# A change to a kernel

A Trainium2 kernel in raw Bass. Each change is traced through the code before it is run; then its result is given, and at the end why.

## The inputs

The reference program's inputs, by name, type and shape:

~~~text
x: float32 [1, 2048, 256]
ctx_1024: float32 [1, 1601, 256]
g_xattn: float32 [1]
g_ffn: float32 [1]
L0_xattn_Wq: float32 [256, 32]
L0_xattn_bq: float32 [32]
L0_xattn_Wk: float32 [256, 32]
L0_xattn_bk: float32 [32]
L0_xattn_Wv: float32 [256, 32]
L0_xattn_bv: float32 [32]
L0_xattn_Wo: float32 [32, 256]
L0_xattn_bo: float32 [256]
L0_ffn_router_w: float32 [256, 8]
L0_ffn_router_b: float32 [8]
L0_ffn_w1: float32 [8, 256, 1024]
L0_ffn_b1: float32 [8, 1024]
L0_ffn_w2: float32 [8, 1024, 256]
L0_ffn_b2: float32 [8, 256]
~~~

## The kernel

This version passes the check below. Parts that the changes do not touch are left out, as marked.

~~~python
from contextlib import ExitStack
import numpy as np
import concourse.bass as bass
from concourse import mybir
F32 = mybir.dt.float32
F32R = mybir.dt.float32r
BF16 = mybir.dt.bfloat16
U16 = mybir.dt.uint16
I32 = mybir.dt.int32
U32 = mybir.dt.uint32
ALU = mybir.AluOpType
ACT = mybir.ActivationFunctionType
AX = mybir.AxisListType
P = 128
S = 2048
D = 256
KEYS = 1601
NH = 8
HD = 4
E = 8
TOPK = 512
FF = 1024
EPS = 1e-5
SCALE = 1.0 / np.sqrt(np.float32(D / NH))
QT = S // P
NC = 4
CT = QT // NC
CW = CT * P
NKT = -(-KEYS // P)
FULLKT = KEYS // P
KREST = KEYS - FULLKT * P
HG = 4
NG = NH // HG
KB = [(0, 512), (512, 512), (1024, 512), (1536, KREST)]
NKB = len(KB) * NG
MAXW = 401
MAXSTEP = 400
QUARTERS = 4
UQ = 2
UW = UQ * P
PARTS = CT // UQ
PER_CHUNK = NG * PARTS
UNITS = NC * PER_CHUNK
TILES = UQ * 2 * QUARTERS
LEAD = 4
PROBS = 6
ROW_V = 28
KROW_M = 24
HALF_BITS = 15
DIGIT = 3
WAYS = 1 << DIGIT
STEPS = HALF_BITS // DIGIT
SPLIT_T = 8
BIG = 4096.0
KD = D // P
NF = FF // P
UP_BANKS = (3, 4, 7)
NT = TOPK // P
PAIRS = NF // 2
LAG = 2
STEPS_F = NF - LAG
DOWN = STEPS_F + NT
C_ID, C_LOW, C_GRP = 0, 128, 256
C_MASK = 384
C_HEAD = 389
C_PT = 391
C_ONE = C_PT + 2 * QT
C_ALL = C_ONE + 128
C_IOTA = C_ALL
C_END = C_IOTA + P
# ... lines 71 to 92 left out
def build(nc, x, ctxt, g_x, g_f, Wq, bq, Wk, bk, Wv, bv, Wo, bo, rw, rb, w1, b1, w2, b2, cf, cdigits, out, x2d):
# ... lines 94 to 101 left out
    with es:
        def sb(name, shape, dt=F32):
            return es.enter_context(nc.sbuf_tensor(name, shape, dt))
        def sem(name):
            return es.enter_context(nc.semaphore(name))
        cst = sb("cst", [P, C_END])
        digits = sb("digits", [P, STEPS, WAYS - 1, E])
        ident = cst[:, C_ID:C_ID + P]
        ident_bf = sb("ident_bf", [P, P], BF16)
# ... lines 111 to 116 left out
        lg = sb("lg", [P, QT, E])
        b1T = sb("b1T", [P, E * NF])
        b2b = sb("b2b", [P, E, D])
        w1raw = sb("w1raw", [P, KD, FF])
        w2raw = sb("w2raw", [P, NF, D])
        w1h = sb("w1h", [P, KD, FF], F32R)
        w1l = sb("w1l", [P, KD, FF], F32R)
        w2h = sb("w2h", [P, NF, D], F32R)
        w2l = sb("w2l", [P, NF, D], F32R)
        arena = ExitStack()
        def ar(name, shape, dt=F32):
            return arena.enter_context(nc.sbuf_tensor(name, shape, dt))
        kpad = ar("kpad", [P, NG, 2, KEYS], BF16)
        vp = ar("vp", [P, NKT, NG, HG, 32])
        qrows = ar("qrows", [P, NG, S], BF16)
# ... lines 132 to 142 left out
        on = ar("on", [P, CT, NG, HG, HD])
# ... lines 144 to 165 left out
        mhalfp = ar("mhalfp", [P, CT])
        b1_sb = ar("b1_sb", [E * NF, P])
        with nc.sbuf_tensor("ctx_sb", [P, NKT, D], F32) as ctx_sb, nc.sbuf_tensor("ctxT", [P, KD, KEYS], F32) as ctxT:
            pass
# ... lines 170 to 174 left out
        toks = sb("toks", [P, NT, D])
        tokh = sb("tokh", [P, KD, TOPK], F32R)
        tokl = sb("tokl", [P, KD, TOPK], F32R)
        hf = sb("hf", [P, 2, TOPK])
        h1h = sb("h1h", [P, NF, TOPK], F32R)
        h1l = sb("h1l", [P, NF, TOPK], F32R)
        onehot = sb("onehot", [P, P, QT], BF16)
        hit = sb("hit", [P, QT, NT], BF16)
# ... lines 183 to 185 left out
        pos_row = sb("pos_row", [P, E * QT], BF16)
        biased = sb("biased", [P, NT, D])
        eo = sb("eo", [P, NT, D])
        rmax = sb("rmax", [P, QT])
        rex = sb("rex", [P, QT, E])
        rsum = sb("rsum", [P, QT])
        score = sb("score", [P, E, QT])
        byt = sb("byt", [P, QT, E])
        bits = sb("bits", [P, 2, QT, E], I32)
        high = sb("high", [P, QT, E], U16)
        rest = sb("rest", [P, 2, QT, E])
        low = sb("low", [P, QT, E], U16)
        ge = sb("ge", [P, WAYS - 1, QT, E], BF16)
        cand = sb("cand", [P, WAYS - 1, E], U16)
        met = sb("met", [P, 2, WAYS, E])
        tops = sb("tops", [P, 2, E])
        gteq = sb("gteq", [P, 2, E * QT], BF16)
        onesw = sb("onesw", [P, 2 * E * QT])
        runs = sb("runs", [P, 2, E, QT])
        offs = sb("offs", [P, 2, E])
        posr = sb("posr", [P, 2, E * QT])
        res = sb("res", [P, E, QT])
        dat = sb("dat", [P, E, QT, 5], BF16)
        gsum = sb("gsum", [P, NT])
        gall = sb("gall", [P, E, NT])
        idx_new = sb("idx_new", [P, NT], U32)
        idx_get = sb("idx_get", [P, NT], U32)
        idx_mid = sb("idx_mid", [P, NT], U32)
        idx_put = sb("idx_put", [P, NT], U32)
        ps = es.enter_context(nc.psum_tensor("ps", [P, 8, 512], F32))
        PV, JOB = 7, 2
        CTX_BANKS = (0, 1, 3, 6)
        job = ps[:, JOB, :]
        s_cst, s_wts, s_gate, s_rwts, s_b1, s_b2 = [sem(n) for n in ("consts_in", "weights_in", "gates_in", "router_in", "b1_in", "b2_in")]
        s_x = [sem(f"x_in{c}") for c in range(NC)]
        s_ctx = [sem(f"ctx_in{c}") for c in range(4)]
        s_zero, s_wrep, s_tg, s_bob, s_bf = [sem(n) for n in ("zeroed", "weights_spread", "tanh_done", "bo_scaled", "consts_cast")]
        s_biasp, s_bias = sem("bias_psum"), sem("bias_ready")
        s_ct, s_ctt, s_ctt1 = sem("ctx_transposed"), sem("ctx_taken_low_half"), sem("ctx_taken_high_half")
        s_kp = sem("k_projected")
        s_v, s_vp = sem("v_transposed"), sem("v_ready")
        s_st1, s_mv1, s_ve1, s_rs1, s_xn = [sem(n) for n in ("ln1_stats", "ln1_mean_var", "ln1_var_eps", "ln1_rstd", "ln1_out")]
        s_st2, s_mv2, s_ve2, s_rs2, s_x2 = [sem(n) for n in ("ln2_stats", "ln2_mean_var", "ln2_var_eps", "ln2_rstd", "ln2_out")]
        s_xb = sem("x_plus_bo")
        s_T, s_Tt, s_Q = sem("xn_transposed"), sem("xn_taken"), sem("q_projected")
        s_xf, s_c1, s_t1, s_c2, s_rows, s_kpad0, s_kpad1 = [sem(n) for n in (
            "qk_biased", "qk_high", "qk_rest", "qk_middle", "qk_rows", "k_padded_group0", "k_padded_group1")]
        s_mm, s_mr, s_nm, s_mhi, s_mp, s_mpl, s_qf = [sem(n) for n in ("max_scores", "max_reduced", "max_negated", "max_high", "max_parts", "max_placed", "q_full")]
        s_sc, s_ex, s_pv, s_o = sem("scores"), sem("probs_ready"), sem("pv_done"), sem("o_taken")
        s_S, s_rec, s_on = sem("o_transposed"), sem("rowsum_inverse"), sem("o_normalised")
        s_N, s_Nt = sem("o_back"), sem("o_back_taken")
        s_W, s_x1, s_X, s_Xt, s_R, s_lg = [sem(n) for n in ("wo_done", "x1_ready", "x2_transposed", "x2T_taken", "router_done", "logits")]
        s_out1, s_x2st = sem("x1_stored"), sem("x2_stored")
        s_b1p, s_b1t = sem("b1_transposed"), sem("b1_ready")
        s_dve = sem("vector_chain")
        s_rd, s_re, s_cmp, s_tot, s_gteq, s_rank = [sem(n) for n in (
            "router_shifted", "router_exp", "compared", "expert_counts", "above_and_equal", "ranks")]
        s_iota = sem("iota_spread")
        s_score, s_dat = sem("router_scores"), sem("score_parts")
        s_gat = [sem(f"rows_gathered{t}") for t in range(NT)]
        s_oh, s_sl, s_slt, s_idx, s_idxt = [sem(n) for n in ("onehots", "slots", "slots_taken", "indices", "indices_taken")]
# ... lines 247 to 255 left out
        def kt_rows(kt):
            return P if kt < FULLKT else KREST
        def at_least(eng, s, n):
            if isinstance(n, int) and n <= 0:
                return
            eng.wait_ge(s, n)
        def apart(eng, s, n):
            at_least(eng, s, n)
            if not isinstance(n, int):
                eng.nop(nofuse=True)
        def unit(u):
            c, r = divmod(u, PER_CHUNK)
            return c, r // PARTS, r % PARTS, r
        def tiles_by(u, i):
            return min(TILES * UNITS, TILES * (u + 1) + TILES * (i + 1 + 2 * LEAD) // (2 * NKT))
        def act_bank(n):
            return n % 3
        def dve_bank(n):
            return 3 + 2 * (n % 2)
        def band(p):
            return slice(64 * p, 64 * p + 64)
        EARLY = tiles_by(0, -1) - TILES
        PLACE = 10
        O_THIS, O_LAST, BACK_AT, WO_AT = (2, 4), (0, 4), (0, 7), (0, 10)
        XN_AT, Q_AT = ((0, 9), (0, 11)), ((1, 3), (1, 6))
        X2_AT, ROUTER_AT = ((2, 6), (2, 8)), (2, 11)
        FIRST_VALUES, FIRST_KEYS, FIRST_QUERIES = (2, 6, 10, 13), (3, 7), 11
        BLOCKS = [("k", j, 0) for j in range(4)] + [("q", 0, 0)] + [("k", j, 1) for j in range(4)] + [("q", 0, 1)]
        def rows_of(c, g):
            return BLOCKS.index(("q", 0, g)) + 1 if c == 0 else NKB + NG * c + g + 1
        def split_rest(eng, op, n, half, w):
            apart(eng, s_rows, n)
            apart(eng, s_c1, n + 1)
            apart(eng, s_xf, n + 1)
            op.tensor_tensor(t1[:, 0:w], xf[:, half, 0:w], c1[:, 0:w], ALU.add).then_inc(s_t1, 1)
        def split_rows(eng, op, n, w, dst):
            apart(eng, s_c2, n + 1)
            op.tensor_tensor(dst, t1[:, 0:w], c2[:, 0:w], ALU.add).then_inc(s_rows, 1)
        @block.sync
        def _(sp):
            sp.sem_inc(s_x2st, 16)
            sp.dma_start(cst[:, :], cf).then_inc(s_cst, 16)
            for t, w in ((wk_sb, Wk), (wq_sb, Wq), (wv_sb, Wv)):
                sp.dma_start(t[:, :, :], w.rearrange("(k p) n -> p k n", p=P)).then_inc(s_wts, 16)
# ... lines 300 to 314 left out
            sp.dma_start(digits[:, :, :], cdigits).then_inc(s_rwts, 16)
            sp.dma_start(b1_sb[:, :], b1.rearrange("e (f p) -> (e f) p", p=P)).then_inc(s_b1, 16)
            sp.dma_start(b2b[:, :, :], b2.rearrange("e h -> (e h)").partition_broadcast(P)).then_inc(s_b2, 16)
            def load_w1(e, half):
                a = FF // 2 * half
                sp.dma_start(w1raw[:, :, a:a + FF // 2], w1_v[:, e, :, a:a + FF // 2]).then_inc(s_w1in[half], 16)
            def load_w2(e, half):
                a = NF // 2 * half
                sp.dma_start(w2raw[:, a:a + NF // 2, :], w2_v[:, e, a:a + NF // 2, :]).then_inc(s_w2in[half], 16)
            for half in range(2):
                load_w1(0, half)
# ... lines 326 to 346 left out
        def _(pool):
# ... lines 348 to 355 left out
            def rstd(c, mv, rs, s_mv, s_ve, s_rs):
                apart(pool, s_mv, c + 1)
                nc.gpsimd.tensor_scalar(rs[:, :], mv[:, :, 1], EPS, None, ALU.add).then_inc(s_ve, 1)
                apart(pool, s_ve, c + 1)
                nc.gpsimd.tensor_tensor(rs[:, :], rs[:, :], mhalfp[:, :], ALU.pow).then_inc(s_rs, 1)
            def add_bo(c):
                apart(pool, s_xn, c + 1)
                nc.gpsimd.tensor_tensor(xs[:, bass.ts(c, CT), :], xs[:, bass.ts(c, CT), :],
                                        bob[:, :].unsqueeze(1).to_broadcast([P, CT, D]), ALU.add).then_inc(s_xb, 1)
            rstd(0, mv1, rstd1, s_mv1, s_ve1, s_rs1)
            for b, (lo, w) in enumerate(KB):
# ... lines 367 to 374 left out
            def ln1_apply(c):
                at_least(pool, s_T, KD * c)
                pool.wait_ge(s_rs1, c + 1)
                for t in range(CT):
                    last = nc.gpsimd.tensor_scalar(xn[:, t, :], xs[:, CT * c + t, :], mv1[:, t, 0:1], rstd1[:, t:t + 1],
                                                   ALU.subtract, ALU.mult)
                last.then_inc(s_xn, 1)
            def ln2_apply(c):
                at_least(pool, s_X, KD * c)
                pool.wait_ge(s_x2st, 16 * (c + 1))
                pool.wait_ge(s_rs2, c + 1)
                for t in range(CT):
                    last = nc.gpsimd.tensor_scalar(x2[:, t, :], xs[:, CT * c + t, :], mv2[:, t, 0:1], rstd2[:, t:t + 1],
                                                   ALU.subtract, ALU.mult)
                last.then_inc(s_x2, 1)
# ... lines 390 to 416 left out
            def gather(e):
                pool.wait_ge(s_idx, e + 1)
                if e > 0:
                    pool.wait_ge(s_tr, KD * e)
                    nc.gpsimd.tensor_copy(idx_get[:, :], idx_new[:, :]).then_inc(s_ig, 1)
                    pool.wait_ge(s_ig, e)
                for t in range(NT):
                    nc.gpsimd.indirect_dma_start(
                        out=toks[:, t, :], out_offset=None, in_=x2d,
                        in_offset=bass.IndirectOffsetOnAxis(ap=idx_get[:, t:t + 1], axis=0)).then_inc(s_gat[t], 16)
            def keep_put(e):
                at_least(pool, s_put, 16 * NT * e)
                apart(pool, s_im, e + 1)
                nc.gpsimd.tensor_copy(idx_put[:, :], idx_mid[:, :]).then_inc(s_ip, 1)
                apart(pool, s_ip, e + 1)
            def keep_mid(e):
                for t in range(NT):
                    pool.wait_ge(s_gat[t], 16 * (e + 1))
                nc.gpsimd.tensor_copy(idx_mid[:, :], idx_get[:, :]).then_inc(s_im, 1)
                apart(pool, s_im, e + 1)
            def scatter(e):
                for t in range(NT):
                    apart(pool, s_eo, NT * e + t + 1)
                    nc.gpsimd.indirect_dma_start(
                        out=out_rows, out_offset=bass.IndirectOffsetOnAxis(ap=idx_put[:, t:t + 1], axis=0),
                        in_=eo[:, t, :], in_offset=None, compute_op=ALU.add).then_inc(s_put, 16)
# ... lines 443 to 463 left out
        def _(act):
            def take(dst, src, s):
                return nc.scalar.activation(dst, src, ACT.Copy).then_inc(s, 1)
            def qk_bias(n, half, kind, g, w, bank, s_ready, cnt_ready):
                col = NG * (kind == "k") + g
                bias = biasqk[:, col:col + 1]
                act.wait_ge(s_ready, cnt_ready)
                at_least(act, s_t1, n)
                if isinstance(n, int) and n < len(BLOCKS):
                    at_least(act, s_v, len([b for b in BLOCKS[:max(n - 1, 0)] if b[0] == "k"]))
                mask = C_MASK + 2 * (kind == "k")
                nc.scalar.activation(c1[:, 0:w], ps[:, bank, 0:w], ACT.Identity, bias=biasneg[:, col:col + 1],
                                     scale=cst[:, mask:mask + 1]).then_inc(s_c1, 1)
                nc.scalar.activation(xf[:, half, 0:w], ps[:, bank, 0:w], ACT.Identity, bias=bias).then_inc(s_xf, 1)
            def take_v(j, g, bank=PV):
                tiles, w = (4, P) if j < 3 else (1, KREST)
                if (j, g) == (0, 0):
                    act.wait_ge(s_zero, 4)
                act.wait_ge(s_v, 4 * g + j + 1)
                for t in range(tiles):
                    last = nc.scalar.activation(vp[0:w, 4 * j + t, g, :, 0:HD],
                                                ps[0:w, bank, P * t:P * t + P].rearrange("p (h r) -> p h r", h=HG)[:, :, ROW_V:], ACT.Copy)
                last.then_inc(s_vp, 1)
            def split_middle(n, kind, w):
                at_least(act, s_rows, n)
                act.wait_ge(s_t1, n + 1)
                mask = C_MASK + 2 * (kind == "k") + 1
                nc.scalar.activation(c2[:, 0:w], t1[:, 0:w], ACT.Copy, scale=cst[:, mask:mask + 1]).then_inc(s_c2, 1)
            act.wait_ge(s_cst, 16)
            nc.scalar.activation(ident_bf[:, :], ident, ACT.Copy).then_inc(s_bf, 1)
            for j in range(4):
                act.wait_ge(s_ct, KD * j + 1)
# ... lines 496 to 513 left out
            def pad_k1(j):
                lo, w = KB[j]
                act.wait_ge(s_rows, 5 + j + 1)
                for b in range(2):
                    last = nc.scalar.activation(kpad[:, 1, b, lo:lo + w], krows[:, j % 2, 0:w], ACT.Copy,
                                                scale=cst[:, C_HEAD + b:C_HEAD + b + 1])
                last.then_inc(s_kpad1, 1)
            taken = [0]
            def next_bank():
                taken[0] += 1
                return act_bank(taken[0] - 1)
# ... lines 525 to 534 left out
            def exp(u, kt, p):
                w = kt_rows(kt)
                step = NKT * u + kt
                act.wait_ge(s_sc, 2 * step + p + 1)
                if p == 0:
                    at_least(act, s_pv, step + 1 - PROBS)
                out_p = probs[0:w, step % PROBS, 2 * p:2 * p + 2, :].rearrange("p h q -> p (h q)")
                nc.scalar.activation(out_p, ps[0:w, next_bank(), :], ACT.Exp, scale=float(SCALE)).then_inc(s_ex, 1)
            def take_o(u):
                c, g, h, r = unit(u)
                act.wait_ge(s_pv, NKT * (u + 1))
                at_least(act, s_S, NG * (c - 1) + g + 1)
                take(osb[:, g, UW * h:UW * h + UW], ps[:, PV, 0:UW], s_o)
            def take_N(c, bank):
                act.wait_ge(s_N, c + 1)
                take(onT[:, :], ps[0:NH * HD, bank, :], s_Nt)
            def take_X(c, k, bank):
                act.wait_ge(s_X, KD * c + k + 1)
                take(x2T[:, k, :], ps[:, bank, :], s_Xt)
            def take_xn(c, k, bank):
                act.wait_ge(s_T, KD * c + k + 1)
                take(xnT[:, k, :], ps[:, bank, :], s_Tt)
# ... lines 557 to 576 left out
            def w1_high(e, pair):
                a = 2 * P * pair
                act.wait_ge(s_w1in[pair // 2], 16 * (e + 1))
                act.wait_ge(s_w1l, PAIRS * (e - 1) + pair + 1)
                take(w1h[:, :, a:a + 2 * P], w1raw[:, :, a:a + 2 * P], s_w1h)
# ... lines 582 to 587 left out
            def rows_high(e):
                for k in range(KD):
                    act.wait_ge(s_tr, KD * e + k + 1)
                    take(tokh[:, k, :], ps[:, 1 + k, :], s_th)
# ... lines 592 to 611 left out
        def _(dve):
            chain = [0]
            def link(ins):
                chain[0] += 1
                ins.then_inc(s_dve, 1)
                dve.wait_ge(s_dve, chain[0])
# ... lines 618 to 644 left out
            def ln_stats(c, src, st, s_st, ts=range(CT)):
                for t in ts:
                    last = nc.vector.bn_stats(st[:, t, :], src(t))
                if t == CT - 1:
                    last.then_inc(s_st, 1)
            def ln_aggr(c, st, mv, s_st, s_mv):
                apart(dve, s_st, c + 1)
                for t in range(CT):
                    last = nc.vector.bn_aggr(mv[:, t, :], st[:, t, :])
                last.then_inc(s_mv, 1)
            def ln_apply(c, src, dst, mv, rs, s_rs, s_done, ts):
                if 0 in ts:
                    dve.wait_ge(s_rs, c + 1)
                for t in ts:
                    last = nc.vector.tensor_scalar(dst[:, t, :], src(t), mv[:, t, 0:1], rs[:, t:t + 1], ALU.subtract, ALU.mult)
                if t == CT - 1:
                    last.then_inc(s_done, 1)
            def xs_tile(c):
                return lambda t: xs[:, bass.ds(CT * c + t, 1), :]
            def ln1_stats(c, ts=range(CT)):
                ln_stats(c, xs_tile(c), stats1, s_st1, ts)
            def ln1_aggr(c):
                ln_aggr(c, stats1, mv1, s_st1, s_mv1)
            def ln1_apply(c, ts=range(CT)):
                if 0 in ts:
                    at_least(dve, s_T, KD * c)
                ln_apply(c, xs_tile(c), xn, mv1, rstd1, s_rs1, s_xn, ts)
            def ln2_stats(c, ts=range(CT)):
                if 0 in ts:
                    apart(dve, s_x1, c + 1)
                ln_stats(c, xs_tile(c), stats2, s_st2, ts)
            def ln2_aggr(c):
                ln_aggr(c, stats2, mv2, s_st2, s_mv2)
            def ln2_apply(c, ts=range(CT)):
                if 0 in ts:
                    dve.wait_ge(s_x2st, 16 * (c + 1))
                ln_apply(c, xs_tile(c), x2, mv2, rstd2, s_rs2, s_x2, ts)
            FIRST2, LAST2 = range(0, CT // 2), range(CT // 2, CT)
            def split(n, half, w, mask, dst):
                split_rest(dve, nc.vector, n, half, w)
                dve.wait_ge(s_t1, n + 1)
                nc.vector.tensor_scalar(c2[:, 0:w], t1[:, 0:w], cst[:, C_MASK + mask + 1:C_MASK + mask + 2], None, ALU.mult).then_inc(s_c2, 1)
                split_rows(dve, nc.vector, n, w, dst)
            dve.wait_ge(s_x[0], 16)
            def take_ctx(j):
                w = KB[j][1]
                dve.wait_ge(s_ct, KD * j + 2)
                nc.vector.tensor_copy(ctxT[:, 1, 512 * j:512 * j + w], ps[:, CTX_BANKS[(KD * j + 1) % 4], 0:w]).then_inc(s_ctt1, 1)
# ... lines 693 to 709 left out
            def next_bank():
                taken[0] += 1
                return dve_bank(taken[0] - 1)
            def max_tile(n):
                u, j = divmod(n, TILES)
                t, a, kq = j // (2 * QUARTERS), j // QUARTERS % 2, j % QUARTERS
                dve.wait_ge(s_mm, n + 1)
                b = next_bank()
                nc.vector.tensor_reduce(mquart[:, t, a, :, kq], ps[:, b:b + 2, 0:MAXW], AX.X, ALU.max).then_inc(s_mr, 1)
                if j == TILES - 1:
                    max_parts(u)
            def max_parts(u):
                dve.wait_ge(s_mr, TILES * (u + 1))
                nc.vector.tensor_reduce(nmax[:, :, :].rearrange("p t (b a) -> p t a b", a=2), mquart[:, :, :, :, :], AX.X, ALU.max,
                                        negate=True).then_inc(s_nm, 1)
                dve.wait_ge(s_nm, u + 1)
                at_least(dve, s_mpl, u)
                nc.vector.tensor_copy(mparts[:, :, :, KROW_M], nmax[:, :, :]).then_inc(s_mhi, 1)
                dve.wait_ge(s_mhi, u + 1)
                nc.vector.tensor_tensor(mparts[:, :, :, KROW_M + 1], nmax[:, :, :], mparts[:, :, :, KROW_M], ALU.subtract).then_inc(s_mp, 1)
            def q_full(u):
                c, g, h, r = unit(u)
                dve.wait_ge(s_mpl, u + 1)
                at_least(dve, s_sc, 2 * NKT * (u + 1 - PER_CHUNK))
                a = CW * c + UW * h
                nc.vector.tensor_tensor(qfull[:, g, UW * h:UW * h + UW], ps[:, next_bank(), 0:UW], qrows[:, g, a:a + UW], ALU.add).then_inc(s_qf, 1)
            def normalise(c, g, bank):
                n = NG * c + g
                sums = ps[:, bank, :].rearrange("p (t h r) -> p t h r", t=CT, h=HG)
                dve.wait_ge(s_S, n + 1)
                nc.vector.reciprocal(rec[:, :, :], sums[:, :, :, HD]).then_inc(s_rec, 1)
                if g == 0:
                    at_least(dve, s_N, c)
                dve.wait_ge(s_rec, n + 1)
                nc.vector.tensor_tensor(on[:, :, g, :, :], sums[:, :, :, 0:HD],
                                        rec[:, :, :].unsqueeze(3).to_broadcast([P, CT, HG, HD]), ALU.mult).then_inc(s_on, 1)
            def residual(c, bank):
                dve.wait_ge(s_W, c + 1)
                dve.wait_ge(s_xb, c + 1)
                rows = xs[:, CT * c:CT * c + CT, :]
                nc.vector.scalar_tensor_tensor(rows, ps[:, bank:bank + 2, :].rearrange("p b (t d) -> p (b t) d", d=D), tg[:, 0:1], rows,
                                               ALU.mult, ALU.add).then_inc(s_x1, 1)
            def w1_low(e, pair):
                a = 2 * P * pair
                dve.wait_ge(s_w1h, PAIRS * e + pair + 1)
                nc.vector.tensor_tensor(w1l[:, :, a:a + 2 * P], w1raw[:, :, a:a + 2 * P],
                                        w1h[:, :, a:a + 2 * P].bitcast(F32), ALU.subtract).then_inc(s_w1l, 1)
            def w2_split(e, pair):
                f, n = 2 * pair, PAIRS * e + pair + 1
                dve.wait_ge(s_w2in[pair // 2], 16 * (e + 1))
                dve.wait_ge(s_dn, DOWN * (e - 1) + (DOWN if pair == PAIRS - 1 else f + 2))
                nc.vector.tensor_copy(w2h[:, f:f + 2, :], w2raw[:, f:f + 2, :]).then_inc(s_w2h, 1)
                dve.wait_ge(s_w2h, n)
                nc.vector.tensor_tensor(w2l[:, f:f + 2, :], w2raw[:, f:f + 2, :],
                                        w2h[:, f:f + 2, :].bitcast(F32), ALU.subtract).then_inc(s_w2l, 1)
            def take_L(c, bank):
                dve.wait_ge(s_R, c + 1)
                nc.vector.tensor_tensor(lg[:, CT * c:CT * c + CT, :], ps[:, bank, 0:CT * E].rearrange("p (t e) -> p t e", e=E),
                                        rbb[:, :].unsqueeze(1).to_broadcast([P, CT, E]), ALU.add).then_inc(s_lg, 1)
            dve.wait_ge(s_zero, 2)
            for n in range(TILES):
# ... lines 771 to 790 left out
                        normalise(c, 0, next_bank())
                    if c > 0 and (r, kt) == O_LAST:
                        normalise(c - 1, 1, next_bank())
                    if c > 0 and (r, kt) == WO_AT:
                        residual(c - 1, next_bank())
                    if c > 0 and r == 1 and kt == 1:
                        ln2_stats(c - 1, FIRST2)
                    if c > 0 and r == 1 and kt == 2:
                        ln2_stats(c - 1, LAST2)
                    if c > 0 and r == 1 and kt == 3:
                        ln2_aggr(c - 1)
                    if c > 0 and (r, kt) == ROUTER_AT:
                        take_L(c - 1, next_bank())
                    if c + 1 < NC and r == 0 and kt == 0:
                        dve.wait_ge(s_x[c + 1], 16)
                        ln1_stats(c + 1, FIRST2)
                    if c + 1 < NC and r == 0 and kt == 1:
                        ln1_stats(c + 1, LAST2)
                    if c + 1 < NC and r == 0 and kt == 2:
                        ln1_aggr(c + 1)
            c = NC - 1
            nc.vector.tensor_copy(low_bf[:, :], cst[:, C_LOW:C_LOW + P])
            nc.vector.tensor_copy(ones_bf[:, :], cst[:, C_ONE:C_ONE + P])
            nc.vector.tensor_copy(iota_b[:, :], cst[:, C_IOTA:C_IOTA + P])
            normalise(c, 1, 3)
            residual(c, 5)
            ln2_stats(c)
            ln2_aggr(c)
            ln2_apply(c)
            dve.wait_ge(s_b1p, 1)
            nc.vector.tensor_copy(b1T[:, :], ps[:, PV, 0:E * NF]).then_inc(s_b1t, 1)
            take_L(c, 2)
            dve.wait_ge(s_lg, NC)
            dve.wait_ge(s_out1, 16 * NC)
            dve.wait_ge(s_x2st, 16 * (NC + 1))
            link(nc.vector.tensor_reduce(rmax[:, :], lg[:, :, :], AX.X, ALU.max))
            nc.vector.tensor_tensor(rex[:, :, :], lg[:, :, :], rmax[:, :].unsqueeze(2).to_broadcast([P, QT, E]),
                                    ALU.subtract).then_inc(s_rd, 1)
            nc.vector.memset(met[:, 0, 0, :], 0.0)
            nc.vector.memset(onesw[:, :], 1.0)
            dve.wait_ge(s_re, 1)
            link(nc.vector.tensor_reduce(rsum[:, :], rex[:, :, :], AX.X, ALU.add))
            link(nc.vector.reciprocal(rsum[:, :], rsum[:, :]))
            link(nc.vector.tensor_tensor(byt[:, :, :], rex[:, :, :], rsum[:, :].unsqueeze(2).to_broadcast([P, QT, E]), ALU.mult))
            byt_bits = byt[:, :, :].bitcast(I32)
            link(nc.vector.tensor_scalar(bits[:, 0, :, :], byt_bits, HALF_BITS, None, ALU.logical_shift_right))
            link(nc.vector.tensor_copy(high[:, :, :], bits[:, 0, :, :]))
            def search_step(n, src, thr_to):
                m = met[:, n % 2, :, :]
                link(nc.vector.tensor_tensor(cand[:, :, :], digits[:, n % STEPS, :, :],
                                             m[:, 0, :].unsqueeze(1).to_broadcast([P, WAYS - 1, E]), ALU.add))
                for a, b in ((0, SPLIT_T), (SPLIT_T, QT)):
                    nc.vector.tensor_tensor(ge[:, :, a:b, :], src[:, a:b, :].unsqueeze(1).to_broadcast([P, WAYS - 1, b - a, E]),
                                            cand[:, :, :].unsqueeze(2).to_broadcast([P, WAYS - 1, b - a, E]), ALU.is_ge).then_inc(s_cmp, 1)
                beside_counts(n)
                dve.wait_ge(s_tot, n + 1)
                link(nc.vector.scalar_tensor_tensor(m[:, 1:, :], ps[:, 1, 0:(WAYS - 1) * E].rearrange("p (w e) -> p w e", e=E), float(TOPK),
                                                    cand[:, :, :], ALU.is_ge, ALU.mult))
                link(nc.vector.tensor_reduce(thr_to, m.rearrange("p w e -> p e w"), AX.X, ALU.max))
            def beside_counts(n):
                if n == 0:
# ... lines 852 to 854 left out
                if n == 2:
                    link(nc.vector.tensor_scalar(rest[:, 0, :, :], bits[:, 1, :, :], 1.0, None, ALU.add))
                if n == STEPS - 1:
                    link(nc.vector.memset(met[:, STEPS % 2, 0, :], 1.0))
                if n == STEPS:
                    nc.vector.tensor_copy(dat[:, :, :, 0:2], cst[:, C_PT:C_PT + 2 * QT].rearrange("p (t j) -> p t j", j=2)
                                          .unsqueeze(1).to_broadcast([P, E, QT, 2]))
                if n == STEPS + 1:
                    link(nc.vector.memset(onesw[:, :].rearrange("p (n t) -> p n t", t=QT)[:, :, 0], 0.0))
            for n in range(STEPS):
                search_step(n, high, met[:, (n + 1) % 2, 0, :] if n < STEPS - 1 else tops[:, 0, :])
            def by_t(a):
                return a.unsqueeze(1).to_broadcast([P, QT, E])
            link(nc.vector.tensor_tensor(rest[:, 1, :, :], high[:, :, :], by_t(tops[:, 0, :]), ALU.subtract))
            link(nc.vector.scalar_tensor_tensor(rest[:, 1, :, :].rearrange("p t e -> p (t e)"), rest[:, 1, :, :].rearrange("p t e -> p (t e)"),
                                                float(1 << 16), rest[:, 0, :, :].rearrange("p t e -> p (t e)"), ALU.mult, ALU.add))
            link(nc.vector.tensor_scalar(low[:, :, :], rest[:, 1, :, :], 0.0, 65535.0, ALU.max, ALU.min))
            for n in range(STEPS, 2 * STEPS):
                search_step(n, low, met[:, (n + 1) % 2, 0, :] if n < 2 * STEPS - 1 else tops[:, 1, :])
            for j, op in enumerate((ALU.is_gt, ALU.is_equal)):
                nc.vector.tensor_tensor(gteq[:, j, :].rearrange("p (e t) -> p t e", t=QT), low[:, :, :], by_t(tops[:, 1, :]), op).then_inc(s_gteq, 1)
# ... lines 876 to 881 left out
            link(nc.vector.tensor_tensor(runs[:, :, :, :].rearrange("p j e t -> p (j e) t"),
                                         runs[:, :, :, :].rearrange("p j e t -> p (j e) t"),
                                         offs[:, :, :].rearrange("p j e -> p (j e)").unsqueeze(2).to_broadcast([P, 2 * E, QT]), ALU.add))
            link(nc.vector.scalar_tensor_tensor(posr[:, :, :].rearrange("p j n -> p (j n)"), runs[:, :, :, :].rearrange("p j e t -> p (j e t)"),
                                                BIG + 1.0, ge_flat, ALU.subtract, ALU.mult))
# ... lines 887 to 891 left out
            def onehots(e, q):
                if q == 0:
                    at_least(dve, s_sl, e)
                a, n = NT * q, QT * e + NT * q
                nc.vector.tensor_tensor(onehot[:, :, a:a + NT], iota_x[:, :, a:a + NT],
                                        pos_row[:, n:n + NT].unsqueeze(1).to_broadcast([P, P, NT]), ALU.is_equal).then_inc(s_oh, 1)
            def hits(e):
                at_least(dve, s_sl, e)
                nc.vector.tensor_tensor(hit[:, :, :], pos_tile[:, QT * e:QT * e + QT].unsqueeze(2).to_broadcast([P, QT, NT]),
                                        iota_b[:, 0:NT].unsqueeze(1).to_broadcast([P, QT, NT]), ALU.is_equal).then_inc(s_hit, 1)
                dve.wait_ge(s_hit, e + 1)
                nc.vector.tensor_tensor(dat_hit[:, :, :, :], dat[:, e, :, :].unsqueeze(2).to_broadcast([P, QT, NT, 5]),
                                        hit[:, :, :].unsqueeze(3).to_broadcast([P, QT, NT, 5]), ALU.mult).then_inc(s_dh, 1)
            ch = chain[0]
            def slots(e):
                dve.wait_ge(s_sl, e + 1)
                got = ps[:, 0, 0:5 * NT].rearrange("p (t j) -> p t j", j=5)
                if e > 1:
                    dve.wait_ge(s_ig, e - 1)
                with nc.allow_low_precision(reason="the sum of two whole numbers below 2048 is exact"):
                    nc.vector.tensor_reduce((idx_get if e == 0 else idx_new)[:, :], got[:, :, 0:2], AX.X, ALU.add).then_inc(s_idx, 1)
                nc.vector.tensor_reduce(gsum[:, :], got[:, :, 2:5], AX.X, ALU.add).then_inc(s_slt, 1)
                dve.wait_ge(s_slt, e + 1)
                nc.vector.tensor_scalar(gall[:, e, :], gsum[:, :], tg[:, 1:2], None, ALU.mult)
            def rows_low(e):
                for k in range(KD):
                    dve.wait_ge(s_th, KD * e + k + 1)
                    nc.vector.tensor_tensor(tokl[:, k, :], ps[:, 1 + k, :], tokh[:, k, :].bitcast(F32), ALU.subtract).then_inc(s_tl, 1)
# ... lines 920 to 951 left out
        def _(pe):
# ... lines 953 to 957 left out
            def k_project(j, g, bank):
                lo, w = KB[j]
                pe.wait_ge(s_ctt, 4 if g else j + 1)
                pe.wait_ge(s_ctt1, 4 if g else j + 1)
                for k in range(KD):
                    last = mm(ps[:, bank, 0:w], wkr[:, k, g, :], ctxT[:, k, lo:lo + w], start=(k == 0), stop=(k == KD - 1))
                last.then_inc(s_kp, 1)
            def transpose_v(j, g, bank=PV):
                n = BLOCKS.index(("k", j, g))
                tiles, w = (4, P) if j < 3 else (1, KREST)
                pe.wait_ge(s_xf, n + 1)
                if g == 0:
                    at_least(pe, s_vp, j)
                for t in range(tiles):
                    last = nc.tensor.transpose(ps[0:w, bank, P * t:P * t + P], xf[:, n % 2, P * t:P * t + w], ident)
                last.then_inc(s_v, 1)
            def transpose_xn(c, k, bank):
                pe.wait_ge(s_xn, c + 1)
                for t in range(CT):
                    last = nc.tensor.transpose(ps[:, bank, P * t:P * t + P], xn[:, t, P * k:P * k + P], ident)
                last.then_inc(s_T, 1)
            def q_project(c, g, bank):
                pe.wait_ge(s_Tt, KD * (c + 1))
                for k in range(KD):
                    last = mm(ps[:, bank, :], wqr[:, k, g, :], xnT[:, k, :], start=(k == 0), stop=(k == KD - 1))
                last.then_inc(s_Q, 1)
# ... lines 984 to 1010 left out
            def next_act(reader):
                n = len(act_readers)
                if n >= 3:
                    pe.wait_ge(*act_readers[n - 3])
                act_readers.append(reader)
                return act_bank(n)
            def next_dve(reader):
                n = len(dve_readers)
                if n >= 2:
                    pe.wait_ge(*dve_readers[n - 2])
                dve_readers.append(reader)
                return dve_bank(n)
# ... lines 1023 to 1038 left out
            def place_max(u):
                pe.wait_ge(s_mp, u + 1)
                bank = next_dve((s_qf, u + 1))
                for t in range(UQ):
                    last = mm(ps[:, bank, P * t:P * t + P], mparts[:, t, :, :].rearrange("p h r -> p (h r)"), ident_bf[:, :], start=True, stop=True)
                last.then_inc(s_mpl, 1)
            def scores(u, kt, p):
                c, g, h, r = unit(u)
                w = kt_rows(kt)
                bank = next_act((s_ex, 2 * (NKT * u + kt) + p + 1))
                for b in range(2):
                    last = mm(ps[0:w, bank, UW * b:UW * b + UW], kpad[band(p), g, b, P * kt:P * kt + w],
                              qfull[band(p), g, UW * h:UW * h + UW], start=True, stop=True)
                last.then_inc(s_sc, 1)
            def pv(u, kt):
                c, g, h, r = unit(u)
                w = kt_rows(kt)
                step = NKT * u + kt
                pe.wait_ge(s_ex, 2 * (step + 1))
                if kt == 0:
                    at_least(pe, s_o, u)
                for hh in range(HG):
                    last = mm(ps[32 * hh:32 * hh + 32, PV, 0:UW], vp[0:w, kt, g, hh, :], probs[0:w, step % PROBS, hh, :],
                              start=(kt == 0), stop=(kt == NKT - 1))
                last.then_inc(s_pv, 1)
            def transpose_o(c, g, bank):
                pe.wait_ge(s_o, PER_CHUNK * c + PARTS * (g + 1))
                for t in range(CT):
                    last = nc.tensor.transpose(ps[:, bank, P * t:P * t + P], osb[:, g, P * t:P * t + P], ident)
                last.then_inc(s_S, 1)
            def transpose_back(c, bank):
                pe.wait_ge(s_on, NG * (c + 1))
                for t in range(CT):
                    last = nc.tensor.transpose(ps[0:NH * HD, bank, P * t:P * t + P],
                                               on[:, t, :, :, :].rearrange("p g h d -> p (g h d)"), ident)
                last.then_inc(s_N, 1)
            def wo(c, bank):
                pe.wait_ge(s_Nt, c + 1)
                for t in range(CT):
                    last = mm(ps[:, bank + t // 2, D * (t % 2):D * (t % 2) + D], onT[:, P * t:P * t + P], wo_sb[:, :], start=True, stop=True)
                last.then_inc(s_W, 1)
            def transpose_x2(c, k, bank):
                pe.wait_ge(s_x2, c + 1)
                for t in range(CT):
                    last = nc.tensor.transpose(ps[:, bank, P * t:P * t + P], x2[:, t, P * k:P * k + P], ident)
                last.then_inc(s_X, 1)
            def router(c, bank):
                pe.wait_ge(s_Xt, KD * (c + 1))
                for t in range(CT):
                    for k in range(KD):
                        last = mm(ps[:, bank, E * t:E * t + E], x2T[:, k, P * t:P * t + P], rw_sb[:, k, :], start=(k == 0), stop=(k == KD - 1))
                last.then_inc(s_R, 1)
            k_project(0, 1, next_act((s_xf, 6)))
# ... lines 1092 to 1111 left out
            for u in range(UNITS):
# ... lines 1113 to 1116 left out
                for kt in range(NKT):
# ... lines 1118 to 1124 left out
                        pv(u, kt - 2)
                    elif u > 0:
                        pv(u - 1, NKT - 2 + kt)
                    if kt == PLACE and u + 1 < UNITS:
                        place_max(u + 1)
                    if (r, kt) == O_THIS:
                        transpose_o(c, 0, next_dve((s_on, NG * c + 1)))
                    if c > 0 and (r, kt) == O_LAST:
                        transpose_o(c - 1, 1, next_dve((s_on, NG * c)))
                    if c > 0 and (r, kt) == BACK_AT:
                        transpose_back(c - 1, next_act((s_Nt, c)))
                    if c > 0 and (r, kt) == WO_AT:
                        wo(c - 1, next_dve((s_x1, c)))
                    if c + 1 < NC and (r, kt) in XN_AT:
                        k = XN_AT.index((r, kt))
                        transpose_xn(c + 1, k, next_act((s_Tt, KD * (c + 1) + k + 1)))
                    if c + 1 < NC and (r, kt) in Q_AT:
                        k = Q_AT.index((r, kt))
                        q_project(c + 1, k, next_act((s_xf, NKB + NG * (c + 1) + k + 1)))
                    if c > 0 and (r, kt) in X2_AT:
                        k = X2_AT.index((r, kt))
                        transpose_x2(c - 1, k, next_act((s_Xt, KD * (c - 1) + k + 1)))
                    if c > 0 and (r, kt) == ROUTER_AT:
                        router(c - 1, next_dve((s_lg, c)))
            c = NC - 1
            for k in range(NKT - 2, NKT):
                pv(UNITS - 1, k)
            pe.wait_ge(s_ex, 2 * NKT * UNITS)
            for sem_n in dve_readers[-2:]:
                pe.wait_ge(*sem_n)
            transpose_o(c, 1, 3)
            pe.wait_ge(s_b1, 16)
            nc.tensor.transpose(ps[:, PV, 0:E * NF], b1_sb[:, :], cst[0:E * NF, C_ID:C_ID + E * NF]).then_inc(s_b1p, 1)
            transpose_back(c, 4)
            wo(c, 5)
            for k in range(KD):
                transpose_x2(c, k, k)
            router(c, 2)
            for n in range(2 * STEPS):
                for t in range(QT):
                    if t % SPLIT_T == 0:
                        pe.wait_ge(s_cmp, 2 * n + t // SPLIT_T + 1)
                    last = mm(ps[:, 1, 0:(WAYS - 1) * E], ones_bf[:, :], ge[:, :, t, :], start=(t == 0), stop=(t == QT - 1))
                last.then_inc(s_tot, 1)
            pe.wait_ge(s_gteq, 2)
            mm(ps[:, 3, 0:2 * P], low_bf[:, :], gteq[:, :, :].rearrange("p j n -> p (j n)"), start=True, stop=False, skip_group_check=True)
            mm(ps[:, 3, P:2 * P], ones_bf[:, :], gteq[:, 0, :], start=False, stop=True, skip_group_check=True).then_inc(s_rank, 1)
            pe.wait_ge(s_dat, 4)
            def fill_slots(e):
                pe.wait_ge(s_dh, e + 1)
                at_least(pe, s_slt, e)
                for t in range(QT):
                    if t % NT == 0:
                        pe.wait_ge(s_oh, QT // NT * e + t // NT + 1)
                    last = mm(ps[:, 0, 0:5 * NT], onehot[:, :, t], dat_hit[:, t, :, :].rearrange("p s j -> p (s j)"),
                              start=(t == 0), stop=(t == QT - 1))
                last.then_inc(s_sl, 1)
            def transpose_rows(e):
                at_least(pe, s_tl, KD * e)
                for t in range(NT):
                    pe.wait_ge(s_gat[t], 16 * (e + 1))
                    for k in range(KD):
                        last = nc.tensor.transpose(ps[:, 1 + k, P * t:P * t + P], toks[:, t, P * k:P * k + P], ident)
                        if t == NT - 1:
                            last.then_inc(s_tr, 1)
            fill_slots(0)
            fill_slots(1)
            transpose_rows(0)
            def up(e, f):
                n = NF * e + f
                pe.wait_ge(s_w1h, PAIRS * e + f // 2 + 1)
                pe.wait_ge(s_w1l, PAIRS * e + f // 2 + 1)
                at_least(pe, s_hf, n - 2)
                terms = [(w, r, k) for k in range(KD) for w, r in ((w1h, tokh), (w1l, tokh), (w1h, tokl))]
                for m, (w, r, k) in enumerate(terms):
                    if f == 0:
                        pe.wait_ge(s_tl if r is tokl else s_th, KD * e + k + 1)
                    last = mm(ps[:, UP_BANKS[f % 3], :], w[:, k, P * f:P * f + P], r[:, k, :], start=(m == 0), stop=(m == len(terms) - 1))
                last.then_inc(s_W1, 1)
            def down(e, f, t):
                out_t = ps[:, 5 + t // 2, D * (t % 2):D * (t % 2) + D]
                for m, (h, w) in enumerate(((h1h, w2h), (h1h, w2l), (h1l, w2h))):
                    last = mm(out_t, h[:, f, P * t:P * t + P], w[:, f, :], start=(f == 0 and m == 0 and t % 2 == 0),
                              stop=(f == NF - 1 and m == 2), skip_group_check=True)
                return last
            def down_ready(e, f):
                pe.wait_ge(s_w2h, PAIRS * e + f // 2 + 1)
                pe.wait_ge(s_w2l, PAIRS * e + f // 2 + 1)
                pe.wait_ge(s_hl, NF * e + f + 1)
            for e in range(E):
                for f in range(NF):
                    up(e, f)
                    if f == NF - 1 and e + 1 < E:
                        transpose_rows(e + 1)
                    if f >= LAG:
                        down_ready(e, f - LAG)
                        if f == LAG:
                            at_least(pe, s_bi, NT * e)
                        for t in range(NT):
                            last = down(e, f - LAG, t)
                        last.then_inc(s_dn, 1)
                    if f == NF - 2 and e + 2 < E:
                        fill_slots(e + 2)
                for f in range(NF - LAG, NF):
                    down_ready(e, f)
                for t in range(NT):
                    for f in range(NF - LAG, NF):
                        last = down(e, f, t)
                    last.then_inc(s_dn, 1)
INS = ["x", "ctx_1024", "g_xattn", "g_ffn", "L0_xattn_Wq", "L0_xattn_bq", "L0_xattn_Wk", "L0_xattn_bk", "L0_xattn_Wv",
       "L0_xattn_bv", "L0_xattn_Wo", "L0_xattn_bo", "L0_ffn_router_w", "L0_ffn_router_b", "L0_ffn_w1", "L0_ffn_b1",
       "L0_ffn_w2", "L0_ffn_b2"]
def kernel(**inputs):
    import concourse.bacc as bacc
    from concourse.bass_utils import run_bass_kernel_spmd
    nc = bacc.Bacc("TRN2", target_bir_lowering=False, num_devices=1)
    arrays = {f"in_{n}": np.ascontiguousarray(inputs[n]) for n in INS}
    arrays["in_consts"], arrays["in_digits"] = constants()
    args = [nc.dram_tensor(n, a.shape, mybir.dt.from_np(a.dtype), kind="ExternalInput").ap() for n, a in arrays.items()]
    out = nc.dram_tensor("out", (1, S, D), F32, kind="ExternalOutput").ap()
    x2d = nc.dram_tensor("x2_rows", (S, D), F32, kind="Internal").ap()
    build(nc, *args, out, x2d)
    r = run_bass_kernel_spmd(nc, [arrays], core_ids=[0])
    return r.results[0]["out"]
~~~

## The check

Each version is built for the chip and then run in the instruction-level simulator with its race detector on. The run must end, and the outputs must be finite and agree with the reference within bounds. A version can fail by a data race, a semaphore race, a deadlock, NaN or inf, wrong values, a read of memory that it has not written, or a refusal by the build. The simulator fills memory that was never written with NaN and refuses most reads of bytes that still belong to an earlier tile.

## Change 1, to the kernel above

~~~diff
--- before.py
+++ after.py
@@ -213,7 +213,7 @@
         idx_mid = sb("idx_mid", [P, NT], U32)
         idx_put = sb("idx_put", [P, NT], U32)
         ps = es.enter_context(nc.psum_tensor("ps", [P, 8, 512], F32))
-        PV, JOB = 7, 2
+        PV, JOB, SPARE = 7, 2, 7
         CTX_BANKS = (0, 1, 3, 6)
         job = ps[:, JOB, :]
         s_cst, s_wts, s_gate, s_rwts, s_b1, s_b2 = [sem(n) for n in ("consts_in", "weights_in", "gates_in", "router_in", "b1_in", "b2_in")]
@@ -818,7 +818,7 @@
             ln2_aggr(c)
             ln2_apply(c)
             dve.wait_ge(s_b1p, 1)
-            nc.vector.tensor_copy(b1T[:, :], ps[:, PV, 0:E * NF]).then_inc(s_b1t, 1)
+            nc.vector.tensor_copy(b1T[:, :], ps[:, 4, 0:E * NF]).then_inc(s_b1t, 1)
             take_L(c, 2)
             dve.wait_ge(s_lg, NC)
             dve.wait_ge(s_out1, 16 * NC)
@@ -1152,23 +1152,32 @@
             pe.wait_ge(s_ex, 2 * NKT * UNITS)
             for sem_n in dve_readers[-2:]:
                 pe.wait_ge(*sem_n)
+            def keep_busy(n):
+                for _ in range(n):
+                    mm(ps[:, SPARE, :], ident_bf[:, :], kpad[:, 0, 0, 0:512], start=True, stop=True)
             transpose_o(c, 1, 3)
+            transpose_back(c, 4)
+            keep_busy(3)
+            wo(c, 5)
             pe.wait_ge(s_b1, 16)
-            nc.tensor.transpose(ps[:, PV, 0:E * NF], b1_sb[:, :], cst[0:E * NF, C_ID:C_ID + E * NF]).then_inc(s_b1p, 1)
-            transpose_back(c, 4)
-            wo(c, 5)
+            nc.tensor.transpose(ps[:, 4, 0:E * NF], b1_sb[:, :], cst[0:E * NF, C_ID:C_ID + E * NF]).then_inc(s_b1p, 1)
+            keep_busy(24)
             for k in range(KD):
                 transpose_x2(c, k, k)
+            keep_busy(3)
             router(c, 2)
+            keep_busy(13)
             for n in range(2 * STEPS):
                 for t in range(QT):
                     if t % SPLIT_T == 0:
                         pe.wait_ge(s_cmp, 2 * n + t // SPLIT_T + 1)
                     last = mm(ps[:, 1, 0:(WAYS - 1) * E], ones_bf[:, :], ge[:, :, t, :], start=(t == 0), stop=(t == QT - 1))
                 last.then_inc(s_tot, 1)
+                keep_busy(9 if n == STEPS - 1 else 5)
             pe.wait_ge(s_gteq, 2)
             mm(ps[:, 3, 0:2 * P], low_bf[:, :], gteq[:, :, :].rearrange("p j n -> p (j n)"), start=True, stop=False, skip_group_check=True)
             mm(ps[:, 3, P:2 * P], ones_bf[:, :], gteq[:, 0, :], start=False, stop=True, skip_group_check=True).then_inc(s_rank, 1)
+            keep_busy(15)
             pe.wait_ge(s_dat, 4)
             def fill_slots(e):
                 pe.wait_ge(s_dh, e + 1)
@@ -1187,8 +1196,12 @@
                         last = nc.tensor.transpose(ps[:, 1 + k, P * t:P * t + P], toks[:, t, P * k:P * k + P], ident)
                         if t == NT - 1:
                             last.then_inc(s_tr, 1)
+                    if e == 0:
+                        keep_busy(3)
             fill_slots(0)
+            keep_busy(6)
             fill_slots(1)
+            keep_busy(4)
             transpose_rows(0)
             def up(e, f):
                 n = NF * e + f
~~~

### Trace

1. The hunks, in diff order.
   - Names: `SPARE = 7` joins `PV, JOB`; it is the same PSUM bank as `PV`.
   - Vector tail: `b1T` is copied from bank 4 instead of bank 7; the wait on `s_b1p` and the increment of `s_b1t` stay.
   - PE tail: `keep_busy(n)` is defined; it issues n matmuls into `ps[:, 7, :]` from `ident_bf` and `kpad[:, 0, 0, 0:512]`, with no wait and no increment.
   - PE tail order: `transpose_back(c, 4)` and `wo(c, 5)` move ahead of the bias transpose, whose output moves to bank 4; bursts of 3, 24, 3 and 13 follow.
   - Search: bursts of 5, or 9 at n = 4, after each count; 15 after the rank matmuls.
   - `transpose_rows(0)`: 3 per t, 12 in all; 6 after `fill_slots(0)` and 4 after `fill_slots(1)`.

2. Are the operands of the new matmul legal? The stationary operand is `ident_bf`, [128, 128] BF16; the moving operand is [128, 512] BF16; the output is 512 fp32, which is 2048 bytes, one bank. The Trainium skill's PSUM page limits one matmul to one bank of 512 fp32, so this fits exactly. Each matmul has `start=True, stop=True` and is its own group. `ident_bf` is written once by ScalarE under `s_bf`, long before the tail, and is used there by `place_max`. The shapes are sound.

3. Does bank 7 still have a reader when the first burst writes it? `take_o(u)` reads `ps[:, PV, 0:UW]` and increments `s_o`. `transpose_o(c, 1, 3)` comes first and waits `s_o` at PER_CHUNK*c + PARTS*2 = 4*3 + 4 = 16, with UNITS = 16. So the last PV reader has completed. The Vector max tiles use banks 3 to 6. The next other user of bank 7 is `up(e, 2)` on the PE itself, which starts a fresh group with `start=(m == 0)`. Nothing reads the junk products in between, on the printed lines. The bank closes.

4. Does the move to bank 4 collide with `transpose_back`? `transpose_back(c, 4)` writes partitions 0 to 31 of bank 4, and ScalarE's `take_N` reads them and increments `s_Nt`. `wo(c, 5)` then runs `pe.wait_ge(s_Nt, c + 1)`, which is 4, before the bias transpose is issued. That transpose therefore follows the ScalarE read. The Vector copy waits `s_b1p` 1 and reads 64 columns (E*NF = 64) on 128 partitions, all of them written. The next write of bank 4 is `up(0, 1)`, which lies behind `s_cmp` and many later Vector increments. Closed by the wait in `wo`.

5. Can the reorder deadlock? Vector runs `residual(c, 5)`, which needs `s_W` 4, then the LN2 work, and only then waits `s_b1p`. `wo` needs `s_Nt`, which needs `s_N`, then `s_on` from `normalise(c, 1, 3)`, which precedes `residual` on Vector. The PE waits `s_b1` for a load issued at the start. `transpose_x2` needs `s_x2`, which `ln2_apply` raises before the `s_b1p` wait. No cycle appears, and the bursts add no waits at all.

6. Who owns the moving bytes? `kpad = ar("kpad", [P, NG, 2, KEYS], BF16)` is the first tensor printed in `arena`, a separate `ExitStack` inside the outer one. Its size is 2*2*1601*2 = 12808 bytes per partition, and the burst reads its first 512*2 = 1024 bytes. The values were written by the key padding and read by `scores`, so before reuse the bytes are initialised. The remaining question is whether `kpad` is alive to the end.

7. The lines between the arena and `toks = sb("toks", ...)` (170 to 174) are left out. The printed lines still indicate that the arena space is reused. Allocation turns from `ar` back to `sb` for exactly the tensors of the routing and FFN phase. The Vector tail also waits `s_out1` at 64 and `s_x2st` at 80 before its first write to `rmax`; stores of x1 and x2 matter to `rmax` only if `rmax` lies on released attention bytes. The language's context managers free a tensor on exit, so the next allocations start where the arena started. The likely tenant of `kpad`'s first bytes is `toks`, [P, 4, 256] fp32 = 4096 bytes, unless an unseen tensor precedes it. Its first 1024 bytes would be `toks[:, 0, :]`, exactly the burst's range.

8. When is `toks[:, 0, :]` written? The Pool's `gather(0)` waits `s_idx` 1. Vector raises that in `slots(0)` after `dve.wait_ge(s_sl, e + 1)`, which is 1. `s_sl` becomes 1 on the last matmul of `fill_slots(0)`. The indirect DMA for t = 0 then writes 256 fp32, or 1024 bytes, per partition into `toks[:, 0, :]`.

9. What orders the bursts against that write? First trip: the bursts before `fill_slots(0)` are ahead of the `s_sl` increment on the PE queue. The Trainium skill's TensorE page states that matmuls start and complete in program order, so those reads precede the gather. Middle: `keep_busy(6)` follows the increment to 1. Vector and Pool need only `s_sl` 1 to continue, and nothing the DMA waits on covers those six matmuls. `keep_busy(4)` after `fill_slots(1)` is in the same position, since `s_sl` 2 is not part of gather 0's chain. Last: inside `transpose_rows(0)` the bursts come after `pe.wait_ge(s_gat[0], 16)`, so they read the landed rows. Before `gather(1)` Pool needs `s_tr` 2, raised by t = 3's transposes; the final `keep_busy(3)` sits after that increment, and gather 1 can rewrite `toks[:, 0, :]` beside it.

10. Does the unused result excuse the read? No value goes wrong: bank 7 is overwritten by `start=True` in `up(0, 2)`, so outputs stay correct whatever bits were multiplied. A race detector judges accesses, however, and a PE read beside a DMA write of the same bytes with no semaphore between them is unordered.

11. Could another tenant change this? `low_bf`, `ones_bf` and `iota_b` are written by Vector without waiting for the last unit's `scores`, so they cannot sit on `kpad` in a passing version. A routing tensor there that is written during the search would meet the search bursts, which likewise carry no handshake. A padding tensor, or an arena kept open, would leave the 1024 bytes untouched; the printed lines do not settle that.

12. Weighing: banks, order of waits and operands close. The remaining fault is the lifetime of `kpad`: ten matmuls after `s_sl` 1 and the last three after `s_tr` read bytes that the gather's DMA probably owns. The forecast is a data race between the PE read of `kpad` and the write of `toks`, with the unseen allocation lines as the doubt.

Verdict before the run: it fails with a data race (chance of passing: 24 in 100).

### Result

The version failed with a data race.

~~~text
RaceCondition: Single-core race (core 0)
WRITE(toks) without proper synchronization with prior op READ(kpad) which is PE instruction #2753, but this WRITE is only synchronized with PE instructions through #2747. The current op is SDMA packets on SWDGE queue 0 (qPoolDynamic) engines 0,1,2,3,4,5,6,7,8,9,10,11,12,13,14,15 (#0 on engine 0).
Prior Instruction I-7946 :  PE Matmult out=[dt.float32@ps_set+3584:[[4096, 128], [1, 512]]] in=[dt.bfloat16@kpad_set:[[6404, 128], [1, 512]], dt.bfloat16@ident_bf_set:[[128, 128], [1, 128]]] start_tensor_calc=True stop_tensor_calc=True tile_size=(128, 128) tile_position=(0, 0) 
Current Instruction I-394 :  PL DMACopy out=[dt.float32@toks_set:[[1024, 128], [1, 256]]] in=[dt.float32@x2_rows_set:[[256, 2048], [1, 256]], dt.uint32@idx_get_set:[[4, 128], [1, 1]], R[Pool_last_index_392]] queue=qPoolDynamic mode=Copy oob_is_err=True cce_op=AluOpType.bypass single_packet=False ant_dge_precooked=False  update:S[rows_gathered0]+=16
~~~

## Trying a fix

Step 9 found it: PE #2753, the last of `keep_busy(6)`, reads `kpad`; the `toks` write is synchronized only through #2747, the end of `fill_slots(0)`. The bursts need operands that live outside `arena` and stay unwritten; `ident_bf`, already their stationary operand, needs no new wait.

~~~diff
--- before.py
+++ after.py
@@ -1155,5 +1155,5 @@
             def keep_busy(n):
                 for _ in range(n):
-                    mm(ps[:, SPARE, :], ident_bf[:, :], kpad[:, 0, 0, 0:512], start=True, stop=True)
+                    mm(ps[:, SPARE, :], ident_bf[:, :], ident_bf[:, :].unsqueeze(1).to_broadcast([P, 4, P]), start=True, stop=True)
             transpose_o(c, 1, 3)
             transpose_back(c, 4)
~~~

Every burst now reads only `ident_bf`, which comes from `sb` and is written once before its earlier PE uses, so no gather can overwrite it. The four repeats keep 512 BF16 columns and the count of matmuls. The search already pairs a three-dimensional moving operand with a flat output. The remaining doubts are a refusal of the step of 0 in the moving operand and a later bank 7 conflict; both look small. Chance of passing: 88 in 100.

The patched version passed the check.

The run confirms that bursts reading only `ident_bf` pass the check, and that the step of 0 is accepted; the patched version was not run on a chip. The patch cures the fault: the bursts no longer read `kpad`, and no wait is added. Burst counts, their places and the 512 columns stay. That #2747 ends `fill_slots(0)` is likely, read from the count of six; the message names no call.

## Why change 1 failed

Rule, from the message: a write must be ordered after every earlier read of its bytes, even a read whose result is discarded. Before the change, `kpad`'s printed readers, the matmuls of `scores`, preceded `fill_slots(0)`, and the TensorE page has matmuls complete in program order.

On a chip only the checker objects: the products land in bank 7, which no printed line reads before `up(0, 2)` overwrites it. Not run.

The trace in hindsight. The forecast was right. Step 9 decided it, in "nothing the DMA waits on covers those six matmuls". The result settles the doubt of steps 7, 11 and 12, which rested on the left-out arena lines: `toks` does lie on `kpad`'s bytes.

Step 11 is false in "so they cannot sit on `kpad`": the last unit's `scores` have g = 1, while the first 6404 bytes are group 0, last read in unit 13. Vector's `normalise(3, 0)`, issued in the unit loop before the tail, waits `s_S` 7, behind `s_o` 14, so the `scores` reads of those bytes are done by then. Step 2 is false in "is used there by `place_max`": that is called in the unit loop, before the tail. Step 9's later bursts are unreported; the patched version removes their `kpad` reads too.

To carry over. When a read is added, even one whose result is discarded, find which tensors share its bytes, released ones included, and check that the next write of those bytes is ordered after the read. A wait for an increment that comes earlier on the reader's queue does not cover the read.
